# A change to a kernel

A Trainium2 kernel in raw Bass. Each change is traced through the code before it is run; then its result is given, and at the end why.

## The inputs

The reference program's inputs, by name, type and shape:

~~~text
x: float32 [32, 128, 128]
ctx_1024: float32 [32, 77, 128]
L0_attn_Wq: float32 [1024, 128]
L0_attn_Wk: float32 [1024, 128]
L0_attn_Wv: float32 [1024, 128]
L0_attn_Wg: float32 [8, 128]
L0_attn_bg: float32 [8]
L0_attn_Wdl: float32 [96, 128]
L0_attn_Lparam: float32 [8, 12]
L0_attn_Wo: float32 [128, 1024]
L0_attn_ln_g: float32 [128]
L0_attn_ln_b: float32 [128]
L0_xattn_Wq: float32 [128, 128]
L0_xattn_bq: float32 [128]
L0_xattn_Wk: float32 [128, 128]
L0_xattn_bk: float32 [128]
L0_xattn_Wv: float32 [128, 128]
L0_xattn_bv: float32 [128]
L0_xattn_Wo: float32 [128, 128]
L0_xattn_bo: float32 [128]
L0_ffn_norm_weight: float32 [128]
L0_ffn_gate_w: float32 [8, 128]
L0_ffn_w1: float32 [8, 256, 128]
L0_ffn_b1: float32 [8, 256]
L0_ffn_w2: float32 [8, 128, 256]
L0_ffn_b2: float32 [8, 128]
L1_attn_Wqkv: float32 [384, 128]
L1_attn_Wout: float32 [128, 128]
L1_attn_Wpos: float32 [16, 4]
L1_attn_coeffs: float32 [4, 101]
L1_xattn_ln_gamma: float32 [128]
L1_xattn_ln_beta: float32 [128]
L1_xattn_w_q: float32 [128, 1024]
L1_xattn_w_kv: float32 [128, 2048]
L1_xattn_w_out: float32 [1024, 128]
L1_xattn_b_out: float32 [128]
L1_xattn_gate: float32 [1]
L1_ffn_router_w: float32 [16, 128]
L1_ffn_gate_up_proj: float32 [16, 128, 256]
L1_ffn_down_proj: float32 [16, 128, 128]
L1_ffn_shared_gate_w: float32 [512, 128]
L1_ffn_shared_up_w: float32 [512, 128]
L1_ffn_shared_down_w: float32 [128, 512]
~~~

## The kernel

This version passes the check below. Parts that the changes do not touch are left out, as marked.

~~~python
from collections import namedtuple
from contextlib import ExitStack
import numpy as np
import concourse.bass as bass
from concourse import mybir
F32 = mybir.dt.float32
BF16 = mybir.dt.bfloat16
U32 = mybir.dt.uint32
I32 = mybir.dt.int32
ALU = mybir.AluOpType
ACT = mybir.ActivationFunctionType
AX = mybir.AxisListType
P = 128
BATCH = 32
T = 128
D = 128
M = 77
G = 4
# ... lines 19 to 34 left out
        self.engine, self.semaphore, self.i, self.per_group, self.links = engine, semaphore, i, per_group, 0
# ... lines 36 to 44 left out
class Core:
# ... lines 46 to 53 left out
        self.ident = self.sbuf("ident", [P, P])
# ... lines 55 to 57 left out
        self.bank = ctx.enter_context(nc.psum_tensor("bank", [P, 8, 512], F32))
    def sbuf(self, name, shape, dtype=F32):
        return self.ctx.enter_context(self.nc.sbuf_tensor(name, shape, dtype))
# ... lines 61 to 63 left out
    def semaphore(self, name):
# ... lines 65 to 78 left out
    def __init__(self, core, sbuf, name, eps=LN_EPS):
        self.core, self.nc, self.eps = core, core.nc, eps
# ... lines 81 to 110 left out
class Norm(Moments):
# ... lines 112 to 129 left out
    def xnT_by_scalar(self, act, i, bank):
        act.wait_ge(self.flipped, at(i, 1, 1))
        self.nc.scalar.copy(self.xnT[:, :], bank[:, :]).then_inc(self.xnT_ready, 1)
class Weights:
    def __init__(self, core):
        self.core, self.loads, self.landed, self.count = core, [], {}, {}
    def load(self, stage, name, shape, source, dtype=F32):
        if stage not in self.landed:
            self.landed[stage] = self.core.ctx.enter_context(self.core.nc.semaphore(f"{stage}_weights_landed"))
# ... lines 139 to 143 left out
    def start_loads(self, sp, wanted):
        for stage, tile, source in self.loads:
            if wanted(stage):
                sp.dma_start(tile[tuple(slice(None) for _ in tile.shape)], source).then_inc(self.landed[stage], 16)
H1 = 8
LEVELS = 8
TB = P // LEVELS
NB = T // TB
# ... lines 152 to 156 left out
PH = 2 * H1
# ... lines 158 to 173 left out
def level_constants():
    band = np.zeros((LEVELS, TB, 2 * T - TB), np.float32)
    for b in range(TB):
        for c in range(2 * T - TB):
            distance = b - (c - (T - TB))
# ... lines 179 to 182 left out
    own = np.tile(np.eye(TB, dtype=np.float32), (LEVELS, 1))
    return band.reshape(P, 2 * T - TB), upto, own
def decay_constants():
    row = np.arange(ROWS)
    copy, n, h = row // PH, row % PH // H1, row % H1
    of_batch = (n[:, None] == np.arange(2)[None, :]).astype(np.float32)
    of_head = (h[:, None] == np.arange(H1)[None, :]).astype(np.float32)
    sign = np.where(copy < PARTS, -1.0, np.where(row < KEY_ROW, 0.0, 1.0)).astype(np.float32)
    part = copy % 4
    before = np.stack([-(part >= 1).astype(np.float32), -(part >= 2).astype(np.float32)], axis=1)
    return np.concatenate([of_batch, of_head * sign[:, None], before], axis=1)
def stage1_weights(w, a):
    heads = "(h s) d -> s h d"
    w.s1_wq = w.load("s1_fold", "w_s1_q", [P, H1, D], a["s1_wq"].rearrange(heads, s=P))
    w.s1_wk = w.load("s1_fold", "w_s1_k", [P, H1, D], a["s1_wk"].rearrange(heads, s=P))
    w.s1_wv = w.load("s1_fold", "w_s1_v", [P, H1, D], a["s1_wv"].rearrange(heads, s=P))
    w.s1_woT = w.load("s1_fold", "w_s1_oT", [P, H1, D], a["s1_woT"].rearrange(heads, s=P))
# ... lines 200 to 203 left out
    w.band = w.load("s1", "w_band", [P, 2 * T - TB], a["band"])
    w.upto = w.load("s1_first", "w_upto", [P, T], a["upto"])
    w.own = w.load("s1", "w_own", [P, TB], a["own"])
    w.s1_rows = w.load("s1_first", "w_s1_rows", [ROWS, 2 + H1 + 2], a["s1_rows"])
def stage1(nc, core, w, a, scratch, bias_dram, waits, following):
    with ExitStack() as local:
        def sbuf(name, shape, dtype=F32):
            return local.enter_context(nc.sbuf_tensor(name, shape, dtype))
# ... lines 212 to 224 left out
        qk = sbuf("s1_qk", [P, H1, D])
        vo = sbuf("s1_vo", [P, H1, D])
        qT = sbuf("s1_qT", [P, 3, NB, H1, TB])
        v = sbuf("s1_v", [P, 3, H1 * D])
        raw = sbuf("s1_raw", [P, G, 1 + LEVELS, H1])
        pre = sbuf("s1_pre", [P, 1 + LEVELS, G, H1])
        log = sbuf("s1_log", [P, 1 + LEVELS, G, H1])
        rates = sbuf("s1_rates", [P, 2, COPIES, PH])
        soft = sbuf("s1_soft", [P, LEVELS, G, H1])
        lam = sbuf("s1_lam", [P, 2, NB, G, H1])
        level = sbuf("s1_level", [P, 2, NB, H1, TB])
# ... lines 236 to 245 left out
        sem = core.plain_semaphore
        constants_ready = sem("s1_constants_ready")
# ... lines 248 to 253 left out
        parts_ready = sem("s1_parts_ready")
        columns_ready = sem("s1_columns_ready")
        moving_ready = sem("s1_moving_ready")
# ... lines 257 to 263 stand in the diff
        rstd_ready = sem("s1_rstd_ready")
        shift_ready = sem("s1_shift_ready")
        xn_ready = sem("s1_xn_ready")
# ... lines 267 to 271 left out
        soft_ready = sem("s1_soft_ready")
        spilled = sem("s1_spilled")
        lam_landed = sem("s1_lam_landed")
# ... lines 275 to 292 left out
        bank = core.bank
        LEVEL, SCORE, OUT = 2, 4, 6
        waits.update(x_of=lambda engine, g: engine.wait_ge(x_ready, g + 1),
                     memory=lambda engine: engine.wait_ge(out_done, BATCH),
# ... lines 297 to 303 stand in the diff
        reversed_bias = (w.s1_wv, w.s1_woT)
        place = {}
        def take(*user):
            place[user] = len(place)
# ... lines 308 to 313 stand in the diff
        def group_at(step, phase):
# ... lines 315 to 320 stand in the diff
                    take("decay", u)
            if 0 <= step + 1 < BATCH:
# ... lines 323 to 325 left out
            if group_at(step, TURN) is not None:
                take("xnT", group_at(step, TURN))
            if group_at(step, SMALLS) is not None:
                take("small", group_at(step, SMALLS))
            if group_at(step, SOFT) is not None:
                take("sums", group_at(step, SOFT))
# ... lines 332 to 339 left out
        def _(sp):
# ... lines 341 to 345 left out
            def rearrange_levels(g):
                sp.wait_ge(soft_ready, g + 1)
                if g:
                    sp.wait_ge(lam_landed, g * 16 * LEVELS)
                sp.dma_start(scratch[:, :, :], soft[:, :, :, :].rearrange("p l n h -> p l (n h)")).then_inc(spilled, 16)
# ... lines 351 to 359 stand in the diff
                sp.wait_ge(bias_spilled, 16)
                for k in range(2):
# ... lines 362 to 366 left out
            w.start_loads(sp, lambda stage: stage == "s1_fold")
# ... lines 368 to 387 left out
        def _(pool):
            def rstd_of(g):
                pool.wait_ge(moments_ready, g + 1)
                nc.gpsimd.tensor_tensor(variance[:, :], moments[:, g % 2, :, 1], core.eps[LN_EPS][:, :],
                                        ALU.add).then_inc(variance_ready, 1)
                pool.wait_ge(variance_ready, g + 1)
                if g >= 2:
                    pool.wait_ge(xn_ready, g - 1)
                nc.gpsimd.tensor_tensor(rstd[:, g % 2, :], variance[:, :], core.minus_half[:, :],
                                        ALU.pow).then_inc(rstd_ready, 1)
            def level_of(b):
                g, n = b // G, b % G
                pool.wait_ge(lam_landed, (g + 1) * 16 * LEVELS)
                if b >= 2:
                    pool.wait_ge(level_done, max(early_of(b - 2), late_of(b - 2)) + 1)
                nc.gpsimd.tensor_tensor(
                    level[:, b % 2, :, :, :],
                    lam[:, g % 2, :, n, :].unsqueeze(3).to_broadcast([P, NB, H1, TB]),
                    w.own[:, :].unsqueeze(1).unsqueeze(1).to_broadcast([P, NB, H1, TB]),
                    ALU.mult).then_inc(level_ready, 1)
            def operands_of(j):
                pool.wait_ge(parts_ready, j // 2 + 1)
                pool.wait_ge(w.landed["s1_first"], w.count["s1_first"])
# ... lines 411 to 413 left out
                shape = [KEY_ROW, NB, H1, TB]
                nc.gpsimd.tensor_tensor(
                    moving[rows, j % 2, :, :].rearrange("p f (a h b) -> p (f a) h b", h=H1, b=TB),
                    parts[rows, j % 2, :].rearrange("p (a b) -> p a b", b=TB).unsqueeze(2).to_broadcast(shape),
# ... lines 418 to 439 left out
            nc.gpsimd.memset(core.ident[:, :], 0.0).then_inc(constants_ready, 1)
            pool.wait_ge(constants_ready, 1)
            nc.gpsimd.affine_select(out=core.ident[:, :], in_=core.ident[:, :], compare_op=ALU.not_equal, fill=1.0, base=0,
# ... lines 443 to 450 stand in the diff
                    operands_of((step - OPERANDS) // 2)
                if group_at(step, G + 1) is not None:
                    rstd2_of(group_at(step, G + 1))
                if group_at(step, G + 2) is not None:
# ... lines 455 to 460 left out
        def _(act):
            def xn_of(g):
                act.wait_ge(shift_ready, g + 1)
                if g >= 3:
                    act.wait_ge(y_ready, G * (g - 2))
                for n in range(G):
                    last = nc.scalar.activation(xn[:, g % 3, n, :], core.x[:, g * G + n, :], ACT.Identity,
                                                bias=shift[:, g % 2, n:n + 1], scale=rstd[:, g % 2, n:n + 1])
                last.then_inc(xn_ready, 1)
# ... lines 470 to 478 left out
            def keep_q(b, c):
# ... lines 480 to 482 left out
                nc.scalar.copy(qT[:, b % 3, :, c * (H1 // 2):(c + 1) * (H1 // 2), :].rearrange("p a h b -> p h a b"),
                               bank[:, ring_bank("q", b, c), :].rearrange("p (h a b) -> p h a b", a=NB,
                                                                          b=TB)).then_inc(drained, 1)
            def keep_v(b, c):
# ... lines 487 to 489 left out
                nc.scalar.copy(v[:, b % 3, c * 512:(c + 1) * 512],
                               bank[:, ring_bank("v", b, c), :]).then_inc(drained, 1)
            def keep_xnT(g):
# ... lines 493 to 495 left out
                nc.scalar.copy(xnT[:, g % 3, :], bank[:, ring_bank("xnT", g), :]).then_inc(drained, 1)
            def keep_small(g):
# ... lines 498 to 500 left out
                nc.scalar.copy(raw[:, :, :, :].rearrange("p n l h -> p (n l h)"),
                               bank[:, ring_bank("small", g), 0:G * SMALL]).then_inc(drained, 1)
            def logs_of(g):
                act.wait_ge(magnitude_ready, g + 1)
                nc.scalar.activation(log[:, :, :, :], log[:, :, :, :], ACT.Exp).then_inc(exp_ready, 1)
                act.wait_ge(exp_ready, g + 1)
                nc.scalar.activation(log[:, :, :, :], log[:, :, :, :], ACT.Ln, bias=1.0).then_inc(log_ready, 1)
            def keep_sums(g):
                act.wait_ge(filled, place["sums", g] + 1)
                if g:
                    act.wait_ge(parts_ready, g)
                nc.scalar.copy(sums[:, :, :].rearrange("p j t -> p (j t)"),
# ... lines 513 to 519 stand in the diff
                nc.scalar.copy(by_head, bank[0:H, ring_bank("by_head", 0), 0:SPAN]).then_inc(drained, 1)
            def keep_bias(k):
# ... lines 522 to 527 stand in the diff
                    for u in units_of(step):
                        decay_of(u)
                    for u in units_of(step):
# ... lines 531 to 536 left out
                if group_at(step, TURN) is not None:
                    keep_xnT(group_at(step, TURN))
                if group_at(step, SMALLS) is not None:
# ... lines 540 to 555 stand in the diff
                    following.by_scalar(act, "keys")
                    following.by_scalar(act, "flip")
                if step == BATCH:
# ... lines 559 to 569 stand in the diff
                dve.wait_ge(x_landed[g % 2], (g // 2 + 1) * 16)
                for n in range(G):
                    last = nc.vector.bn_stats(stats[:, n, :], core.x[:, g * G + n, :])
                last.then_inc(stats_ready, 1)
                dve.wait_ge(stats_ready, g + 1)
                core.hold_vector()
                if g >= 2:
                    dve.wait_ge(shift_ready, g - 1)
                for n in range(G):
                    last = nc.vector.bn_aggr(moments[:, g % 2, n, :], stats[:, n, :])
                last.then_inc(moments_ready, 1)
            def shift_of(g):
                dve.wait_ge(rstd_ready, g + 1)
                if g >= 2:
                    dve.wait_ge(xn_ready, g - 1)
                nc.vector.scalar_tensor_tensor(shift[:, g % 2, :], moments[:, g % 2, :, 0], -1.0,
                                               rstd[:, g % 2, :], ALU.mult, ALU.mult).then_inc(shift_ready, 1)
            def magnitude_of(g):
                dve.wait_ge(drained, place["small", g] + 1)
                if g == 0:
                    dve.wait_ge(w.landed["s1_first"], w.count["s1_first"])
                nc.vector.tensor_tensor(
                    pre[:, :, :, :].rearrange("p l n h -> p n l h"), raw[:, :, :, :],
                    w.s1_bias[:, :].rearrange("p (l h) -> p l h", h=H1).unsqueeze(1).to_broadcast(
                        [P, G, 1 + LEVELS, H1]), ALU.add).then_inc(pre_ready, 1)
                dve.wait_ge(pre_ready, g + 1)
                nc.vector.scalar_tensor_tensor(log[:, :, :, :], pre[:, :, :, :], -1.0, pre[:, :, :, :], ALU.mult,
                                               ALU.min).then_inc(magnitude_ready, 1)
            def soft_of(g):
                dve.wait_ge(log_ready, g + 1)
# ... lines 600 to 605 stand in the diff
                    last = nc.vector.scalar_tensor_tensor(
                        rates[:, j, :, :], pre[:, 0, n, :].rearrange("p n h -> p (n h)").unsqueeze(1).to_broadcast(shape),
# ... lines 608 to 615 stand in the diff
                    rows = slice(0, KEY_ROW)
                    for early, to in ((True, TH), (False, T)):
                        nc.vector.tensor_copy(columns_of(rows, k, early),
                                              of_batch[rows, :].unsqueeze(2).to_broadcast([KEY_ROW, 2, to]))
                    rows = slice(KEY_ROW, ROWS)
                    nc.vector.tensor_copy(
                        moving[rows, k, :, :].rearrange("p f (a h b) -> p (f a) h b", h=H1, b=TB),
                        of_head[rows, :].unsqueeze(1).unsqueeze(3).to_broadcast(
                            [ROWS - KEY_ROW, NB, H1, TB])).then_inc(rows_ready, 1)
# ... lines 625 to 637 left out
            def columns_of_keys(j):
                dve.wait_ge(parts_ready, j // 2 + 1)
                if j >= 2:
                    dve.wait_ge(filled, place["decay", late_of(2 * j - 3)] + 1)
                rows = slice(KEY_ROW, ROWS)
                for early, to in ((True, TH), (False, T)):
                    shape = [ROWS - KEY_ROW, 2, to]
                    last = nc.vector.tensor_tensor(
                        columns_of(rows, j % 2, early), parts[rows, j % 2, 0:to].unsqueeze(1).to_broadcast(shape),
                        of_batch[rows, :].unsqueeze(2).to_broadcast(shape), ALU.mult)
                last.then_inc(columns_ready, 1)
# ... lines 649 to 655 left out
            def product(b, u, into, rows, t):
                return nc.vector.tensor_tensor(
                    aT[into, b % 2, :, t].rearrange("p h (a b) -> p a h b", b=TB),
                    bank[rows, SCORE + u % 2, :].rearrange("p (a h b) -> p a h b", h=H1, b=TB),
                    weight[rows, u % 2, :].rearrange("p (a h b) -> p a h b", h=H1, b=TB), ALU.mult)
# ... lines 661 to 699 left out
            for step in range(FIRST, LAST):
                if group_at(step, G + 2) is not None:
                    z_of(group_at(step, G + 2))
                if 0 <= step < BATCH:
                    for u in units_of(step):
                        weight_of(u)
                if 2 <= step <= BATCH + 1:
# ... lines 707 to 729 stand in the diff
                if step == BATCH - 4:
                    following.by_vector(dve, "norm")
        @block.tensor
        def _(pe):
            def fill(*user):
# ... lines 735 to 747 stand in the diff
                    pe.wait_ge(constants_ready, 2)
                pe.wait_ge(xn_ready, g + 1)
                for n in range(G):
                    last = nc.tensor.transpose(bank[:, into, n * T:(n + 1) * T], xn[:, g % 3, n, :],
                                               core.ident[:, :])
                last.then_inc(filled, 1)
            def small_of(g):
                into = fill("small", g)
                if g == 0:
                    pe.wait_ge(w.landed["s1_first"], w.count["s1_first"])
# ... lines 758 to 767 left out
                                            rates[:, j, :, :].rearrange("p r c -> p (r c)"), w.upto[:, :],
                                            start=True, stop=True)
                last.then_inc(filled, 1)
# ... lines 771 to 782 stand in the diff
            def logdecay_of(u, into):
                b = batch_of(u)
                j, n = b // 2, b % 2
# ... lines 786 to 797 left out
            def level_part(b, u, a, rows, **position):
                start = T - TB - TB * a
                c = a % (NB // 2)
                return nc.tensor.matmul(
                    bank[rows, LEVEL + u % 2, c * H1 * TB:(c + 1) * H1 * TB],
# ... lines 803 to 843 left out
            def filters():
                into = fill("filtered", 0)
                pe.wait_ge(w.landed["bias"], w.count["bias"])
# ... lines 847 to 853 left out
            def flip_bias(k):
                into = fill("bias", k)
                pe.wait_ge(bias_landed, 32)
                half, first = k // 2, 4 * (k % 2)
# ... lines 858 to 863 stand in the diff
                    for u in units_of(step):
                        level_of(u)
# ... lines 866 to 877 left out
                if group_at(step, TURN) is not None:
                    flip_xn(group_at(step, TURN))
                if group_at(step, SMALLS) is not None:
# ... lines 881 to 891 stand in the diff
                    head_bias()
                if 0 <= step - BIAS < 4:
# ... lines 894 to 906 left out
class Softmax:
    def __init__(self, core, sbuf, name, keys, bias=None, shares=False):
        self.core, self.nc, self.keys, self.bias, self.shares = core, core.nc, keys, bias, shares
# ... lines 910 to 926 left out
    def lower_by_vector(self, dve, i, u):
# ... lines 928 to 935 left out
        if self.bias is None:
# ... lines 937 to 951 left out
    def banks_read(self):
        return self.lowered if self.bias is None else self.biased
# ... lines 954 to 967 left out
    def flip_by_tensor(self, pe, i, u, norm=None):
        nc = self.nc
        pe.wait_ge(self.share_ready if self.shares else self.exp_ready, at(i, U, u + 1))
        for q in (2 * u, 2 * u + 1):
            pe.wait_ge(self.pT_ready, at(i, QUADS, max(q - 1, 0)))
            if norm is not None and q == 2 * NORM_FLIP:
                pe.wait_ge(norm.xnT_ready, at(i + 1, 1, 1))
            for j in range(4):
                last = nc.tensor.transpose(self.core.bank[0:self.keys, FLIP + q % 2, j * T:(j + 1) * T],
                                           self.p[:, u % 2, 4 * (q % 2) + j, :], self.core.ident[:, :])
# ... lines 978 to 1003 left out
def narrow_attention(nc, core, w, s, t, before, stack, ctxT_dram=None, bias=None):
# ... lines 1005 to 1008 left out
    def sbuf(name, shape, dtype=F32):
        return stack.enter_context(nc.sbuf_tensor(s + name, shape, dtype))
# ... lines 1011 to 1027 left out
    def x_at(b, count=1):
# ... lines 1029 to 1034 left out
    sem = core.plain_semaphore
# ... lines 1036 to 1062 left out
    bank = core.bank
# ... lines 1064 to 1073 left out
    for step in range(BATCH + 1):
# ... lines 1075 to 1102 left out
    def by_gpsimd(pool, piece, following=None):
        def rstd_of(g):
            pool.wait_ge(moments_ready, g + 1)
            if g and not cross:
                pool.wait_ge(xn_ready, G * g)
            nc.gpsimd.tensor_scalar(minus_mean[:, :], moments[:, :, 0], -1.0, 0.0, ALU.mult,
                                    ALU.add).then_inc(minus_mean_ready, 1)
            nc.gpsimd.tensor_tensor(variance[:, :], moments[:, :, 1], core.eps[LN_EPS][:, :],
                                    ALU.add).then_inc(variance_ready, 1)
            pool.wait_ge(variance_ready, g + 1)
            nc.gpsimd.tensor_tensor(rstd[:, :], variance[:, :], core.minus_half[:, :],
                                    ALU.pow).then_inc(rstd_ready, 1)
            pool.wait_ge(minus_mean_ready, g + 1)
            pool.wait_ge(rstd_ready, g + 1)
            nc.gpsimd.tensor_tensor(shift[:, :], minus_mean[:, :], rstd[:, :], ALU.mult).then_inc(shift_ready, 1)
# ... lines 1118 to 1137 left out
        if piece == "norm":
            pool.wait_ge(w.landed[s], w.count[s])
# ... lines 1140 to 1180 left out
    def by_scalar(act, piece, following=None):
        def xn_of(g, batches=range(G)):
            act.wait_ge(shift_ready, g + 1)
            if g:
                act.wait_ge(filled, place["xn", g - 1] + 1)
            for n in batches:
                nc.scalar.activation(xn[:, n, :], x_at(g * G + n)[:, 0, :], ACT.Identity,
                                     bias=shift[:, n:n + 1],
                                     scale=rstd[:, n:n + 1]).then_inc(xn_ready, 1)
        def keep_xnT(g):
            act.wait_ge(filled, place["xn", g] + 1)
            nc.scalar.copy(xnT[:, :], bank[:, flip_bank("xn", g), :]).then_inc(drained, 1)
        def keep_k(g):
# ... lines 1194 to 1199 left out
            else:
                nc.scalar.copy(out, into).then_inc(drained, 1)
# ... lines 1202 to 1234 left out
        def keep_bias():
            act.wait_ge(filled, place["bias", 0] + 1)
            nc.scalar.copy(bo[:, :], bank[:, flip_bank("bias", 0), 0:D]).then_inc(drained, 1)
# ... lines 1238 to 1240 left out
        if piece == "keys":
            act.wait_ge(w.landed[s], w.count[s])
# ... lines 1243 to 1254 left out
        for step in range(BATCH + 1):
# ... lines 1256 to 1283 left out
    def by_vector(dve, piece, following=None):
        def moments_of(g):
            before.x_of(dve, g)
            for n in range(G):
                last = nc.vector.bn_stats(stats[:, n, :], x_at(g * G + n)[:, 0, :])
            last.then_inc(stats_ready, 1)
            dve.wait_ge(stats_ready, g + 1)
            core.hold_vector()
            for n in range(G):
                last = nc.vector.bn_aggr(moments[:, n, :], stats[:, n, :])
            last.then_inc(moments_ready, 1)
# ... lines 1295 to 1342 left out
        if piece == "norm":
            moments_of(0)
            if cross:
                dve.wait_ge(w.landed[s], w.count[s])
# ... lines 1347 to 1355 left out
        for step in range(BATCH + 3):
# ... lines 1357 to 1380 left out
    def by_tensor(pe, piece, following=None):
# ... lines 1382 to 1456 left out
        if piece == "keys":
            pe.wait_ge(w.landed[s], w.count[s])
# ... lines 1459 to 1474 left out
        for step in range(BATCH + 3):
# ... lines 1476 to 1505 left out
    def main(following=None):
        nonlocal p, peak, pT, v, ones, inverse, oT
        with ExitStack() as local:
            def late(name, shape):
                return local.enter_context(nc.sbuf_tensor(s + name, shape, F32))
# ... lines 1511 to 1519 left out
            def _(sp):
# ... lines 1521 to 1526 left out
            def _(pool):
                by_gpsimd(pool, "main", following)
            @core.block.scalar
            def _(act):
                by_scalar(act, "main", following)
            @core.block.vector
            def _(dve):
                by_vector(dve, "main", following)
            @core.block.tensor
            def _(pe):
                by_tensor(pe, "main", following)
    after = After(x_of=lambda engine, g: engine.wait_ge(x_ready, G * (g + 1)),
                  memory=lambda engine: engine.wait_ge(x_ready, BATCH), score_banks=None, work_bank=None,
                  gather=None, turns=Turns(place, filled, drained, flip_bank, wait_turn))
# ... lines 1541 to 1590 left out
def stage3(nc, core, w, a, sorted_dram, done_dram, regions_cleared, before, stack):
    def sbuf(name, shape, dtype=F32):
        return stack.enter_context(nc.sbuf_tensor("s3_" + name, shape, dtype))
# ... lines 1594 to 1620 left out
    earlier = sbuf("earlier", [P, P], BF16)
# ... lines 1622 to 1634 left out
    def sem(name):
        return core.ctx.enter_context(nc.semaphore("s3_" + name))
# ... lines 1637 to 1643 left out
    constants_ready = sem("constants_ready")
# ... lines 1645 to 1671 left out
    bank = core.bank
# ... lines 1673 to 1735 left out
    def clear_rows(sp, region, k, done):
        count = (region.stop - region.start) // CLEARINGS3
        piece = sorted_dram[region.start + k * count:region.start + (k + 1) * count, :]
        sp.dma_start(piece.rearrange("(p j) d -> p (j d)", p=P).rearrange("p (r c) -> p r c", c=GT),
                     zero[:, :].unsqueeze(1).to_broadcast([P, count * D // P // GT, GT])).then_inc(done, 16)
# ... lines 1741 to 1764 left out
    def by_gpsimd(pool, piece, following=None):
# ... lines 1766 to 1799 left out
        if piece == 0:
            nc.gpsimd.memset(zero[:, :], 0.0).then_inc(zero_ready, 1)
            pool.wait_ge(w.landed["s6"], w.count["s6"])
# ... lines 1803 to 1805 left out
            nc.gpsimd.tensor_copy(earlier[:, :], w.earlier[:, :]).then_inc(constants_ready, 1)
# ... lines 1807 to 1819 left out
        for step, g in sent_at(18).items():
# ... lines 1821 to 1880 left out
        if step in (1, 2):
            add_part(dve, g, step - 1, 0, G)
    def by_scalar(act, piece, following=None):
# ... lines 1884 to 1923 left out
        def keep_combineT(g):
            act.wait_ge(filled_of("ahead or combine", g), place_of("ahead or combine", g) + 1)
            nc.scalar.copy(combineT[:, :], bank[0:E3, turn_bank("ahead or combine", g), :]).then_inc(drained, 1)
# ... lines 1927 to 1932 left out
        def keep_counts():
            act.wait_ge(filled, turn["counts", 0] + 1)
            nc.scalar.copy(counts[:, :], bank[:, turn_bank("counts", 0), 0:E3]).then_inc(drained, 1)
# ... lines 1936 to 1955 left out
        def keep_hidden(q):
            u = FIRST + q
            hidden_free(u)
            for c in range(CHUNKS):
                act.wait_ge(filled, turn["hidden", q, c] + 1)
                nc.scalar.copy(hT[:, u % 2, c, :], bank[:, turn_bank("hidden", q, c), :]).then_inc(drained, 1)
        if piece in range(BATCH + 1):
# ... lines 1963 to 1971 left out
            if piece in TOKENS_AT:
                act.wait_ge(w.landed["s3"], w.count["s3"])
# ... lines 1974 to 2021 left out
    def by_vector(dve, piece, following=None):
        def moments_of(g):
            before.x_of(dve, g)
            if g:
                dve.wait_ge(moments_ready, g)
            for n in range(G):
                last = nc.vector.bn_stats(stats[:, n, :], core.x[:, g * G + n, :])
            last.then_inc(stats_ready, 1)
            dve.wait_ge(stats_ready, g + 1)
            core.hold_vector()
            for n in range(G):
                last = nc.vector.bn_aggr(moments[:, g, n, :], stats[:, n, :])
            last.then_inc(moments_ready, 1)
        def route(g):
# ... lines 2036 to 2056 left out
            if g >= DENSE:
# ... lines 2058 to 2061 left out
                if j == 0:
                    dve.wait_ge(constants_ready, 1)
# ... lines 2064 to 2166 left out
        if piece in range(BATCH + 3):
            if piece % G == 3 and piece > G:
                moments_of(piece // G - 1)
            if piece in CHOSEN_AT:
                g = CHOSEN_AT[piece]
                if g == DENSE:
                    dve.wait_ge(w.landed["s3"], w.count["s3"])
                    dve.wait_ge(w.landed["s6"], w.count["s6"])
# ... lines 2175 to 2181 left out
        dve.wait_ge(w.landed["s3"], w.count["s3"])
        dve.wait_ge(w.landed["s6"], w.count["s6"])
# ... lines 2184 to 2215 left out
    def by_tensor(pe, piece, following=None):
# ... lines 2217 to 2328 left out
        if piece in range(BATCH + 1):
            for name, g in ROUTED_AT[piece]:
                pe.wait_ge(w.landed["s3"], w.count["s3"])
# ... lines 2332 to 2341 left out
        pe.wait_ge(w.landed["s3"], w.count["s3"])
# ... lines 2343 to 2393 left out
    def main(following):
        nonlocal b1_all, b2_all, h, padded, ends, starts, gaps, passed, skipped, owner, owners, owners_index, pairs, pairs_index
        nonlocal place, done
        with ExitStack() as local:
            def late(name, shape, dtype=F32):
                return local.enter_context(nc.sbuf_tensor("s3_" + name, shape, dtype))
# ... lines 2400 to 2416 left out
            def _(sp):
                by_sync(sp)
            @core.block.gpsimd
            def _(pool):
                by_gpsimd(pool, "main", following)
            @core.block.scalar
            def _(act):
                by_scalar(act, "main", following)
            @core.block.vector
            def _(dve):
                by_vector(dve, "main", following)
            @core.block.tensor
            def _(pe):
# ... lines 2430 to 2438 left out
    after = After(x_of=x_of, memory=lambda engine: engine.wait_ge(core.set_back, 1),
                  score_banks=lambda pe: pe.wait_ge(hT_ready, CHUNKS * UNITS3),
                  work_bank=lambda pe: pe.wait_ge(out_used, LAST), gather=gather,
                  spent=lambda pool: pool.wait_ge(out_used, FIRST + QUADS3), results=late_results)
# ... lines 2443 to 2449 left out
    before = row[None, :] - np.arange(TAPS)[:, None]
# ... lines 2451 to 2501 left out
def stage5(nc, core, w, ctxT_dram, route, x_from):
    with ExitStack() as local:
        def sbuf(name, shape, dtype=F32):
            return local.enter_context(nc.sbuf_tensor(name, shape, dtype))
# ... lines 2506 to 2513 left out
        vo = w.bias
# ... lines 2515 to 2525 left out
        sem = core.plain_semaphore
# ... lines 2527 to 2551 left out
        bank = core.bank
# ... lines 2553 to 2559 left out
        for step in range(BATCH + 1):
# ... lines 2561 to 2576 left out
        FOLDS = 4
# ... lines 2578 to 2582 left out
        def _(sp):
# ... lines 2584 to 2592 left out
        def _(pool):
            x_from(pool)
            pool.wait_ge(w.landed["s5"], w.count["s5"])
            pool.wait_ge(w.landed["s6"], w.count["s6"])
            nc.gpsimd.memset(ctx[:, :, :, 0:LEFT], 0.0)
            nc.gpsimd.memset(ctx[:, :, :, LEFT + M:WIDE], 0.0).then_inc(cleared, 1)
            def rstd_of(g, which):
                k = 2 * g + which
                pool.wait_ge(moments_ready, k + 1)
                nc.gpsimd.tensor_tensor(variance[:, :], moments[:, which, :, 1], core.eps[LN_EPS][:, :],
                                        ALU.add).then_inc(variance_ready, 1)
                pool.wait_ge(variance_ready, k + 1)
                nc.gpsimd.tensor_tensor(rstd[:, which, :], variance[:, :], core.minus_half[:, :],
                                        ALU.pow).then_inc(rstd_ready, 1)
# ... lines 2607 to 2637 left out
        def _(act):
            x_from(act)
            act.wait_ge(w.landed["s5"], w.count["s5"])
            act.wait_ge(w.landed["s6"], w.count["s6"])
# ... lines 2642 to 2647 left out
            def keep_key(g, h):
# ... lines 2649 to 2651 left out
                nc.scalar.copy(kT[:, g % 2, h, :], bank[:, ring_bank("k", g, h), 0:GM]).then_inc(drained, 1)
# ... lines 2653 to 2671 left out
            for k in range(FOLDS):
                act.wait_ge(keys_folded, k + 1)
                nc.scalar.activation(folded(kq, k), fold_bank(k), ACT.Copy, scale=float(DH5) ** -0.5).then_inc(kq_ready, 1)
# ... lines 2675 to 2697 left out
        def _(dve):
            x_from(dve)
            dve.wait_ge(w.landed["s5"], w.count["s5"])
            dve.wait_ge(w.landed["s6"], w.count["s6"])
            def moments_of(g, which, source):
                k = 2 * g + which
                for n in range(G):
                    last = nc.vector.bn_stats(stats[:, n, :], source(n))
                last.then_inc(stats_ready, 1)
                dve.wait_ge(stats_ready, k + 1)
                core.hold_vector()
                for n in range(G):
                    last = nc.vector.bn_aggr(moments[:, which, n, :], stats[:, n, :])
                last.then_inc(moments_ready, 1)
            def xn_of(g):
                dve.wait_ge(rstd_ready, 2 * g + 1)
                for n in range(G):
                    nc.vector.tensor_scalar(xn[:, n, :], core.x[:, g * G + n, :], moments[:, 0, n, 0:1],
                                            rstd[:, 0, n:n + 1], ALU.subtract, ALU.mult).then_inc(xn_ready, 1)
                dve.wait_ge(xn_ready, G * (g + 1))
                moments_of(g, 1, lambda n: xn[:, n, :])
# ... lines 2719 to 2762 left out
            for k in range(FOLDS):
# ... lines 2764 to 2766 left out
                nc.vector.tensor_copy(folded(vo, k), fold_bank(FOLDS + k)).then_inc(vo_ready, 1)
# ... lines 2768 to 2787 left out
        def _(pe):
            x_from(pe)
            pe.wait_ge(w.landed["s5"], w.count["s5"])
            pe.wait_ge(w.landed["s6"], w.count["s6"])
            def fold(k, left, right, folded):
                for pair in range(H // 4):
                    for e in range(2):
                        c, rows = H // 4 * k + pair, slice(DH5 * e, DH5 * (e + 1))
                        last = nc.tensor.matmul(fold_bank(2 * k + e)[:, pair, :], left[rows, c % PAIRS, :],
                                                right[rows, c % PAIRS, :], start=True, stop=True,
                                                tile_position=(DH5 * e, 0))
                        if pair == H // 4 - 1:
                            last.then_inc(folded, 1)
# ... lines 2801 to 2826 left out
            def scores_of(b):
                g, n = b // G, b % G
                pe.wait_ge(drained, max(place["xn", g], place["k", g, H - 1]) + 1)
                if b == 0:
                    pe.wait_ge(vo_ready, FOLDS)
# ... lines 2832 to 2862 left out
            pe.wait_ge(kq_ready, FOLDS)
# ... lines 2864 to 2901 left out
    w.earlier = w.load("s6", "w_earlier", [P, P], a["earlier"])
# ... lines 2903 to 2905 left out
class Routing:
    def __init__(self, core, w, stack, sorted_dram, regions_cleared):
        self.core, self.nc, self.w, self.sorted_dram = core, core.nc, w, sorted_dram
        self.regions_cleared = regions_cleared
        def sbuf(name, shape, dtype=F32):
            return stack.enter_context(core.nc.sbuf_tensor("s6_" + name, shape, dtype))
        def sem(name):
            return core.plain_semaphore("s6_" + name)
# ... lines 2914 to 2928 left out
        self.earlier = sbuf("earlier", [P, P], BF16)
        self.before = sbuf("before", [P, BATCH, E6])
# ... lines 2931 to 2934 left out
        self.constants_ready = sem("constants_ready")
# ... lines 2936 to 2973 left out
    def constants_by_gpsimd(self):
# ... lines 2975 to 2977 left out
        self.nc.gpsimd.tensor_copy(self.earlier[:, :], self.w.earlier[:, :]).then_inc(self.constants_ready, 1)
    def by_vector(self, dve, step):
        nc, w = self.nc, self.w
        for g, k in self.phases(step):
# ... lines 2982 to 3001 left out
            if k == 4:
# ... lines 3003 to 3024 left out
                if g == 0:
                    dve.wait_ge(self.constants_ready, 1)
# ... lines 3027 to 3073 left out
    def by_scalar(self, act, step):
        nc, bank, ring = self.nc, self.core.bank, self.ring
        for g, k in self.phases(step):
            if k == 2:
                act.wait_ge(ring.filled, ring.place["xnT", g] + 1)
                nc.scalar.copy(self.xnT(g), bank[:, ring.bank("xnT", g), :]).then_inc(ring.drained, 1)
# ... lines 3080 to 3096 left out
        nc, bank, ring = self.nc, self.core.bank, self.ring
# ... lines 3098 to 3127 left out
def stage6(nc, core, w, route, out, sorted_dram, done_dram, x_from):
    with ExitStack() as local:
        def sbuf(name, shape, dtype=F32):
            return local.enter_context(nc.sbuf_tensor(name, shape, dtype))
# ... lines 3132 to 3152 left out
        sem = core.plain_semaphore
# ... lines 3154 to 3167 left out
        bank, ring = core.bank, route.ring
# ... lines 3169 to 3182 left out
        for step in range(BATCH + 2, LAST):
# ... lines 3184 to 3199 left out
        def _(sp):
# ... lines 3201 to 3224 left out
        def _(pool):
# ... lines 3226 to 3239 left out
        def _(act):
# ... lines 3241 to 3247 left out
            def keep_rows(q):
# ... lines 3249 to 3251 left out
                nc.scalar.copy(rowsT[:, q % 2, :], bank[:, ring.bank("rows", q), :]).then_inc(ring.drained, 1)
# ... lines 3253 to 3259 left out
            def keep_hidden(q):
# ... lines 3261 to 3263 left out
                nc.scalar.copy(hiddenT[:, q % 2, :], bank[:, ring.bank("hidden", q), :]).then_inc(ring.drained, 1)
# ... lines 3265 to 3290 left out
        def _(dve):
# ... lines 3292 to 3395 left out
        def _(pe):
# ... lines 3397 to 3522 left out
def program(nc, a, out):
    scratch = nc.dram_tensor("lam_scratch", [P, LEVELS, G * H1], F32, kind="Internal").ap()
# ... lines 3525 to 3527 left out
    with ExitStack() as ctx:
        core = Core(nc, ctx)
# ... lines 3530 to 3538 left out
        with nc.Block() as block:
# ... lines 3540 to 3544 left out
            stage1(nc, core, w, a, scratch, bias_dram, waits, second)
# ... lines 3546 to 3560 left out
            def _(sp):
                for stage in w.landed:
                    sp.wait_ge(w.landed[stage], w.count[stage])
# ... lines 3564 to 3573 left out
~~~

## The check

Each version is built for the chip and then run in the instruction-level simulator with its race detector on. The run must end, and the outputs must be finite and agree with the reference within bounds. A version can fail by a data race, a semaphore race, a deadlock, NaN or inf, wrong values, a read of memory that it has not written, or a refusal by the build. The simulator fills memory that was never written with NaN and refuses most reads of bytes that still belong to an earlier tile.

## Change 1, to the kernel above

~~~diff
--- before.py
+++ after.py
@@ -257,7 +257,8 @@
         bias_spilled = sem("s1_bias_spilled")
         bias_landed = sem("s1_bias_landed")
         fold_done = sem("s1_fold_done")
-        fold_kept = sem("s1_fold_kept")
+        qk_kept = sem("s1_qk_kept")
+        vo_kept = sem("s1_vo_kept")
         stats_ready = sem("s1_stats_ready")
         moments_ready = sem("s1_moments_ready")
         variance_ready = sem("s1_variance_ready")
@@ -297,7 +298,8 @@
                      score_banks=lambda pe: pe.wait_ge(aT_ready, UNITS1),
                      work_bank=lambda pe: pe.wait_ge(y_ready, BATCH))
         FIRST, LAST = -2 * G, BATCH + 3
-        FOLD, FOLDS = 2, 5
+        FOLD, FOLDS, WARM = 2, 4, 6
+        WARMING = 40
         FILTERED, BY_HEAD, BIAS = 10, 11, 22
         filtered = w.s1_wq[0:FILTERS, 0:2, :].rearrange("p k d -> p (k d)")[:, 0:SPAN]
         by_head = w.s1_wk[0:H, 0:2, :].rearrange("p k d -> p (k d)")[:, 0:SPAN]
@@ -308,6 +310,10 @@
         def ring_bank(*user):
             return RINGED[place[user] % len(RINGED)]
         of_batch, of_head = w.s1_rows[:, 0:2], w.s1_rows[:, 2:2 + H1]
+        def lam_rows(g, l):
+            return lam[l * TB:(l + 1) * TB, g % 2, :, :, :].rearrange("b a n h -> b a (n h)")
+        def scratch_rows(l):
+            return scratch[:, l, :].rearrange("(a b) c -> b a c", b=TB)
         def columns_of(rows, k, early):
             columns = stationary[rows, k, 0:2 * TH] if early else stationary[rows, k, 2 * TH:]
             return columns.rearrange("p (n t) -> p n t", n=2)
@@ -315,6 +321,10 @@
             g, rest = divmod(step - phase, G)
             return g if rest == 0 and 0 <= g < GROUPS else None
         NORM, SCALE, TURN, SMALLS, MAGNITUDE, SOFT, OPERANDS = -8, -7, -6, -5, -4, -3, -2
+        def normed_at(step):
+            return 1 if step == TURN else group_at(step, NORM) if step != NORM + G else None
+        def scaled_at(step):
+            return 1 if step == MAGNITUDE else group_at(step, SCALE) if step != SCALE + G else None
         for step in range(FIRST, LAST):
             if 0 <= step < BATCH:
                 for u in units_of(step):
@@ -351,9 +361,8 @@
                 sp.wait_ge(spilled, (g + 1) * 16)
                 if g >= 2:
                     sp.wait_ge(level_ready, G * (g - 1))
-                for l in range(LEVELS):
-                    sp.dma_start(lam[l * TB:(l + 1) * TB, g % 2, :, :, :].rearrange("b a n h -> b a (n h)"),
-                                 scratch[:, l, :].rearrange("(a b) c -> b a c", b=TB)).then_inc(lam_landed, 16)
+                for l in range(LEVELS if g else LEVELS // 2):
+                    sp.dma_start(lam_rows(g, l), scratch_rows(l)).then_inc(lam_landed, 16)
             def spread_bias():
                 sp.wait_ge(drained, place["by_head", 0] + 1)
                 sp.dma_start(bias_dram[:, :], by_head).then_inc(bias_spilled, 16)
@@ -443,8 +452,8 @@
                                     pattern=[[-1, P]], channel_multiplier=1).then_inc(constants_ready, 1)
             nc.gpsimd.memset(aT[:, :, :, 0:TH], 0.0).then_inc(corner_cleared, 1)
             for step in range(FIRST, LAST):
-                if group_at(step, NORM) is not None:
-                    rstd_of(group_at(step, NORM))
+                if normed_at(step) is not None:
+                    rstd_of(normed_at(step))
                 if 0 <= step + 1 < BATCH:
                     level_of(step + 1)
                 if step % 2 == 0 and 0 <= step - OPERANDS < BATCH:
@@ -513,7 +522,7 @@
                                bank[0:ROWS, ring_bank("sums", g), 0:2 * T]).then_inc(drained, 1)
             def keep_filtered():
                 act.wait_ge(filled, place["filtered", 0] + 1)
-                act.wait_ge(fold_kept, H1)
+                act.wait_ge(fold_done, FOLDS)
                 nc.scalar.copy(filtered, bank[0:FILTERS, ring_bank("filtered", 0), 0:SPAN]).then_inc(drained, 1)
             def keep_by_head():
                 act.wait_ge(filled, place["by_head", 0] + 1)
@@ -522,6 +531,14 @@
                 act.wait_ge(filled, place["bias", k] + 1)
                 nc.scalar.copy(w.bias[:, 4 * k:4 * k + 4, :].rearrange("p h t -> p (h t)"),
                                bank[:, ring_bank("bias", k), :]).then_inc(drained, 1)
+            def keep_vo(c):
+                act.wait_ge(fold_done, 2 * c + 2)
+                nc.scalar.copy(vo[:, 4 * c:4 * c + 4, :].rearrange("p h d -> p (h d)"),
+                               bank[:, FOLD + 2 * c + 1, :]).then_inc(vo_kept, 1)
+            def load_last_levels():
+                act.wait_ge(spilled, 16)
+                for l in range(LEVELS // 2, LEVELS):
+                    nc.scalar.dma_start(lam_rows(0, l), scratch_rows(l)).then_inc(lam_landed, 16)
             nc.scalar.preload_act_table_set("natural_log_exp_and_others")
             for step in range(FIRST, LAST):
                 if 0 <= step < BATCH:
@@ -540,16 +557,20 @@
                     keep_small(group_at(step, SMALLS))
                 if group_at(step, SOFT) is not None:
                     keep_sums(group_at(step, SOFT))
+                if step == SOFT:
+                    keep_vo(0)
+                    load_last_levels()
+                    keep_vo(1)
                 if step == FILTERED:
                     keep_filtered()
                 if step == BY_HEAD:
                     keep_by_head()
                 if 0 <= step - BIAS < 4:
                     keep_bias(step - BIAS)
-                if group_at(step, SCALE) is not None:
-                    xn_of(group_at(step, SCALE))
                 if group_at(step, MAGNITUDE) is not None:
                     logs_of(group_at(step, MAGNITUDE))
+                if scaled_at(step) is not None:
+                    xn_of(scaled_at(step))
                 if step == BATCH - 3:
                     following.by_scalar(act, "norm")
                 if step == BATCH - 1:
@@ -559,11 +580,11 @@
                     following.by_scalar(act, "queries")
         @block.vector
         def _(dve):
-            def fold_keep(h):
-                dve.wait_ge(fold_done, h + 1)
-                into = FOLD + h % FOLDS
-                nc.vector.tensor_scalar(qk[:, h, :], bank[:, into, 0:D], float(D) ** -0.5, None, ALU.mult)
-                nc.vector.tensor_copy(vo[:, h, :], bank[:, into, D:2 * D]).then_inc(fold_kept, 1)
+            def keep_qk(c):
+                dve.wait_ge(fold_done, 2 * c + 1)
+                nc.vector.tensor_scalar(qk[:, 4 * c:4 * c + 4, :].rearrange("p h d -> p (h d)"),
+                                        bank[:, FOLD + 2 * c, :], float(D) ** -0.5, None,
+                                        ALU.mult).then_inc(qk_kept, 1)
             def moments_of(g):
                 if g == 0:
                     dve.wait_ge(constants_ready, 2)
@@ -600,6 +621,8 @@
                 if g:
                     dve.wait_ge(filled, place["sums", g - 1] + 1)
                     dve.wait_ge(spilled, g * 16)
+                nc.vector.scalar_tensor_tensor(soft[:, :, :, :], pre[:, 1:, :, :], 0.0, log[:, 1:, :, :], ALU.max,
+                                               ALU.add).then_inc(soft_ready, 1)
                 shape = [P, COPIES, PH]
                 for j in range(2):
                     n = slice(2 * j, 2 * j + 2)
@@ -608,8 +631,6 @@
                         0.0, log[:, 0, n, :].rearrange("p n h -> p (n h)").unsqueeze(1).to_broadcast(shape),
                         ALU.max, ALU.add)
                 last.then_inc(rates_ready, 1)
-                nc.vector.scalar_tensor_tensor(soft[:, :, :, :], pre[:, 1:, :, :], 0.0, log[:, 1:, :, :], ALU.max,
-                                               ALU.add).then_inc(soft_ready, 1)
             def constant_rows():
                 dve.wait_ge(w.landed["s1_first"], w.count["s1_first"])
                 for k in range(2):
@@ -707,23 +728,27 @@
                     y_of(step - 2)
                 if group_at(step, G + 1) is not None:
                     moments2_of(group_at(step, G + 1))
-                if group_at(step, NORM) is not None:
-                    moments_of(group_at(step, NORM))
-                if group_at(step, SCALE) is not None:
+                if normed_at(step) is not None:
+                    moments_of(normed_at(step))
+                if group_at(step, SCALE) is not None and step != SCALE + G:
                     shift_of(group_at(step, SCALE))
-                if step == SCALE:
+                if step == TURN:
                     constant_rows()
+                    shift_of(1)
+                if step == OPERANDS:
+                    keep_qk(0)
                 if group_at(step, OPERANDS) is not None:
                     parts_of(group_at(step, OPERANDS))
-                if step % 2 == 0 and 0 <= step - OPERANDS < BATCH:
+                if step % 2 == 0 and 0 < step - OPERANDS < BATCH:
                     columns_of_keys((step - OPERANDS) // 2)
                 if group_at(step, MAGNITUDE) is not None:
                     magnitude_of(group_at(step, MAGNITUDE))
                 if group_at(step, SOFT) is not None:
                     soft_of(group_at(step, SOFT))
-                if step == SOFT:
-                    for h in range(H1):
-                        fold_keep(h)
+                if step == OPERANDS:
+                    keep_qk(1)
+                if step == OPERANDS:
+                    columns_of_keys(0)
                 if 0 <= step < BATCH:
                     for u in units_of(step):
                         aT_of(u)
@@ -735,13 +760,13 @@
                 if place[user] >= len(RINGED):
                     pe.wait_ge(drained, place[user] - len(RINGED) + 1)
                 return ring_bank(*user)
-            def fold(h):
-                into = FOLD + h % FOLDS
-                if h >= FOLDS:
-                    pe.wait_ge(fold_kept, h - FOLDS + 1)
-                nc.tensor.matmul(bank[:, into, 0:D], w.s1_wq[:, h, :], w.s1_wk[:, h, :], start=True, stop=True)
-                nc.tensor.matmul(bank[:, into, D:2 * D], w.s1_wv[:, h, :], w.s1_woT[:, h, :], start=True,
-                                 stop=True).then_inc(fold_done, 1)
+            def fold(k):
+                left, right = (w.s1_wv, w.s1_woT) if k % 2 else (w.s1_wq, w.s1_wk)
+                for j in range(4):
+                    h = k // 2 * 4 + j
+                    last = nc.tensor.matmul(bank[:, FOLD + k, j * D:(j + 1) * D], left[:, h, :], right[:, h, :],
+                                            start=True, stop=True)
+                last.then_inc(fold_done, 1)
             def flip_xn(g):
                 into = fill("xnT", g)
                 if g == 0:
@@ -771,12 +796,16 @@
             def query_of(b, c):
                 into = fill("q", b, c)
                 pe.wait_ge(drained, place["xnT", b // G] + 1)
+                if b == 0:
+                    pe.wait_ge(qk_kept, c + 1)
                 for k in range(H1 // 2):
                     last = nc.tensor.matmul(bank[:, into, k * T:(k + 1) * T], qk[:, c * (H1 // 2) + k, :],
                                             xnT[:, b // G % 3, b % G * T:(b % G + 1) * T], start=True, stop=True)
                 last.then_inc(filled, 1)
             def value_of(b, c):
                 into = fill("v", b, c)
+                if b == 0:
+                    pe.wait_ge(vo_kept, c + 1)
                 nc.tensor.matmul(bank[:, into, :], xnT[:, b // G % 3, b % G * T:(b % G + 1) * T],
                                  vo[:, c * (H1 // 2):(c + 1) * (H1 // 2), :].rearrange("p h d -> p (h d)"),
                                  start=True, stop=True).then_inc(filled, 1)
@@ -858,6 +887,9 @@
                 nc.tensor.matmul(bank[:, into, :], w.flip[:, :],
                                  reversed_bias[half][:, first:first + 4, :].rearrange("p h t -> p (h t)"), start=True,
                                  stop=True).then_inc(filled, 1)
+            pe.wait_ge(constants_ready, 2)
+            for _ in range(WARMING):
+                nc.tensor.transpose(bank[:, WARM, 0:P], core.ident[:, :], core.ident[:, :])
             for step in range(FIRST, LAST):
                 if 0 <= step < BATCH:
                     logdecays_of(step)
@@ -881,11 +913,12 @@
                     small_of(group_at(step, SMALLS))
                 if group_at(step, SOFT) is not None:
                     sums_of(group_at(step, SOFT))
+                if step == MAGNITUDE:
+                    pe.wait_ge(w.landed["s1_fold"], w.count["s1_fold"])
+                    fold(0)
                 if step == SOFT:
-                    pe.wait_ge(w.landed["s1_fold"], w.count["s1_fold"])
-                    for h in range(H1):
-                        fold(h)
-                    pe.wait_ge(fold_kept, H1)
+                    for k in range(1, FOLDS):
+                        fold(k)
                 if step == FILTERED:
                     filters()
                 if step == BY_HEAD:
~~~

### Trace

1. The hunks, in order.
- 257: semaphore `fold_kept` becomes `qk_kept` and `vo_kept`.
- 297: `FOLDS` goes 5→4; `WARM = 6` and `WARMING = 40` are new.
- 308: `lam_rows` and `scratch_rows` name the two DMA operands.
- 315: `normed_at` and `scaled_at` move group 1.
- 351: SP loads only levels 0..3 for g=0.
- 443: Pool uses `normed_at`.
- 513/522: `keep_filtered` waits on `fold_done`; new `keep_vo` and `load_last_levels` on ScalarE.
- 540: ScalarE calls them at SOFT; `logs_of` goes before `xn_of`.
- 559: `keep_qk` replaces `fold_keep`.
- 600/608: `soft` is computed before `rates`.
- 707: VectorE order changes.
- 735: `fold(k)` fills banks 2..5.
- 771: waits in `query_of` and `value_of`.
- 858: forty transposes into bank 6.
- 881: fold(0) at MAGNITUDE, folds 1..3 at SOFT, the final wait removed.

2. Schedule functions. With NORM=-8 and G=4, `normed_at` gives step -8→0, -6→1 and -4→None (`NORM + G`), then 0→2, 4→3. `scaled_at` gives -7→0, -4→1, -3→None, 1→2. VectorE `shift_of` gives -7→0, -6→1 explicitly, -3 excluded, 1→2. Each group appears once on Pool, ScalarE and VectorE, in rising order, so the counters `moments_ready`, `rstd_ready`, `shift_ready` and `xn_ready` still count groups.

3. Does early group 1 overwrite `stats` or `variance`? `shift_of(0)` at -7 waits `rstd_ready` 1, which follows the pow of group 0, which follows `moments_ready` 1. So bn_aggr(0) has finished with `stats`, and pow(0) with `variance`, before `moments_of(1)` begins. `moments`, `rstd` and `shift` take slot 1, and `xn[:, 1]` is fresh. For g=2, `dve.wait_ge(shift_ready, g - 1)` and `pool.wait_ge(xn_ready, g - 1)` need 1, met at -7. No hazard here.

4. Can group 1 block? VectorE at -6 runs moments_of(1), constant_rows, shift_of(1). shift_of(1) needs `rstd_ready` 2, and Pool at -6 needs only `moments_ready` 2. ScalarE at -4 runs logs_of(0), which needs `magnitude_ready` 1 from VectorE at -4, then xn_of(1) with `shift_ready` 2 from -6. Formerly moments_of(1) already stood ahead of `magnitude_of(0)`; the only thing it newly precedes is `constant_rows`, whose printed wait is a weight load. The load code of x is left out; nothing printed makes it depend on `rows_ready`. No cycle.

5. Fold arithmetic. k=0: heads 0..3 of wq/wk into bank 2; k=1: heads 0..3 of wv/woT into bank 3; k=2: heads 4..7 into bank 4; k=3: bank 5. Each bank gets four 128-column fp32 outputs, 512 in all, exactly 2 KiB. Does `start=True` on the second matmul spoil the first? The Trainium skill's page on PSUM says it clears written-bits over the bank, not data; each product is a single matmul, so nothing accumulates afterwards. `fold_done` counts 1..4. `keep_qk(c)` waits 2c+1 (1, 3) and reads banks 2, 4; `keep_vo(c)` waits 2c+2 (2, 4) and reads banks 3, 5. Counts and banks agree. VectorE and ScalarE may both read PSUM, and writes go to fp32 SBUF.

6. What did `pe.wait_ge(fold_kept, H1)` protect? First, qk and vo before use: `query_of(0, c)` now waits `qk_kept` c+1 and `value_of(0, c)` waits `vo_kept` c+1; c=0 reads heads 0..3 and c=1 reads 4..7, matching the copies. Second, banks 2..5 before reuse: LEVEL is 2, 3 and SCORE is 4, 5. `level_of(u)` starts at step 0. The ring takes under `if 0 <= step + 1 < BATCH:` put batch 0's next-step work at step -1; the body is left out. If those are q and v, TensorE has met `qk_kept` 2 and `vo_kept` 2 before step 0.

7. A second check for these banks: level(0) also depends on `level_ready`, hence on `lam_landed` 128, hence on ScalarE's `load_last_levels`, issued after keep_vo(0). Issue is not completion, so this alone proves little for bank 3. For scores, the q operands of batch 0 must exist, and both halves carry waits on `qk_kept`. The placement of the value matmul rests on the left-out lines; the visible loop shape supports step -1.

8. Third, weight buffers reused: `filtered` overwrites `w.s1_wq`. `act.wait_ge(fold_done, FOLDS)` is 4, the end of every fold read. `by_head` overwrites `w.s1_wk` later on the same ScalarE stream. SP's bias loads into wv/woT follow `drained` of by_head, which is behind that wait. Closed.

9. ScalarE at SOFT: keep_sums(0), keep_vo(0), `act.wait_ge(spilled, 16)`, four DMAs, keep_vo(1). TensorE at -3 runs sums_of(0), then folds 1..3 without waits apart from weights at -4. The spill needs `soft_ready` 1 from VectorE `soft_of(0)` at -3, which needs `log_ready` 1 from ScalarE at -4. No wait leads back to ScalarE at -3: VectorE's keep_qk(0) stands at -2, after soft_of(0). No deadlock.

10. `lam_landed` now gets increments from two queues. For g=0: 4×16 from SP plus 4×16 from ScalarE = 128. Can a wait be met by a mixture? The waits are 128(g+1) in level_of and 128g in rearrange_levels. SP waits 128 before spilling g=1, so no later increment exists until all eight landed. The Trainium skill's DMA page warns against shared counts on partial values; here only the total is awaited. `spilled` 16 is likewise unambiguous, since spill 1 follows 128. Writes are partitions 0..63 and 64..127, disjoint. Scratch is rewritten only after 128, so ScalarE's reads are done. Closed.

11. `soft` before `rates`: both read pre and log, both complete on the same in-order engine. `soft` is overwritten after `spilled` g*16, `rates` after `filled` of sums g-1; both waits still precede. `rates_ready` remains on the last rates instruction.

12. VectorE at -2: keep_qk(0), parts_of(0), keep_qk(1), columns_of_keys(0). The loop condition `0 < step - OPERANDS` drops only j=0, restored explicitly. `parts_ready` 1 is issued earlier on the same engine. Fold counts 1 and 3 come from TensorE at -3. Closed.

13. Warm-up: `constants_ready` 2 follows Pool's affine_select, so `core.ident` is written. The output is fp32 into bank 6, columns 0..127. Nobody reads it, and the OUT matmuls come much later on TensorE, whose PSUM writes land in issue order. The old five fold banks 2..6 already covered bank 6, so it was free at this time.

14. Semaphore growth is one name; space is unchanged. The riskiest access is TensorE's first reuse of banks 2..5 after the removed wait. The `qk_kept` and `vo_kept` waits for batch 0 close it, with the left-out step placement as remaining doubt. The split `lam_landed` comes next and closes by totals. No fault was established, so the forecast is that the version passes.

Verdict before the run: it passes the check (chance of passing: 84 in 100).

### Result

The version passed the check. It also gave the right result on a Trainium2 chip.

## Why change 1 passed

A near version failed with a data race:

~~~text
PsumBankConflict: PSUM bank conflict (core 0): Activation READ(bank) and the earlier DVE READ(bank) both use PSUM bank 2, partitions 0-31, and nothing orders them: the earlier instruction is DVE instruction #32 and engine Activation is only synchronized with DVE instructions through #31.
[cut]
~~~

From that version to this one (the hunks that bear on the fault; 8 others are left out):

~~~diff
--- before.py
+++ after.py
@@ -299,5 +299,5 @@
                      work_bank=lambda pe: pe.wait_ge(y_ready, BATCH))
         FIRST, LAST = -2 * G, BATCH + 3
-        FOLD, FOLDS = 2, 5
+        FOLD, FOLDS, WARM = 2, 4, 6
         WARMING = 40
         FILTERED, BY_HEAD, BIAS = 10, 11, 22
@@ -532,7 +532,8 @@
                 nc.scalar.copy(w.bias[:, 4 * k:4 * k + 4, :].rearrange("p h t -> p (h t)"),
                                bank[:, ring_bank("bias", k), :]).then_inc(drained, 1)
-            def keep_vo(h):
-                act.wait_ge(fold_done, h + 1)
-                nc.scalar.copy(vo[:, h, :], bank[:, FOLD + h % FOLDS, D:2 * D]).then_inc(vo_kept, 1)
+            def keep_vo(c):
+                act.wait_ge(fold_done, 2 * c + 2)
+                nc.scalar.copy(vo[:, 4 * c:4 * c + 4, :].rearrange("p h d -> p (h d)"),
+                               bank[:, FOLD + 2 * c + 1, :]).then_inc(vo_kept, 1)
             def load_last_levels():
                 act.wait_ge(spilled, 16)
@@ -582,7 +581,8 @@
         @block.vector
         def _(dve):
-            def keep_qk(h):
-                dve.wait_ge(fold_done, h + 1)
-                nc.vector.tensor_scalar(qk[:, h, :], bank[:, FOLD + h % FOLDS, 0:D], float(D) ** -0.5, None,
+            def keep_qk(c):
+                dve.wait_ge(fold_done, 2 * c + 1)
+                nc.vector.tensor_scalar(qk[:, 4 * c:4 * c + 4, :].rearrange("p h d -> p (h d)"),
+                                        bank[:, FOLD + 2 * c, :], float(D) ** -0.5, None,
                                         ALU.mult).then_inc(qk_kept, 1)
             def moments_of(g):
@@ -763,12 +761,11 @@
                     pe.wait_ge(drained, place[user] - len(RINGED) + 1)
                 return ring_bank(*user)
-            def fold(h):
-                into = FOLD + h % FOLDS
-                if h >= FOLDS:
-                    pe.wait_ge(qk_kept, h - FOLDS + 1)
-                    pe.wait_ge(vo_kept, h - FOLDS + 1)
-                nc.tensor.matmul(bank[:, into, 0:D], w.s1_wq[:, h, :], w.s1_wk[:, h, :], start=True, stop=True)
-                nc.tensor.matmul(bank[:, into, D:2 * D], w.s1_wv[:, h, :], w.s1_woT[:, h, :], start=True,
-                                 stop=True).then_inc(fold_done, 1)
+            def fold(k):
+                left, right = (w.s1_wv, w.s1_woT) if k % 2 else (w.s1_wq, w.s1_wk)
+                for j in range(4):
+                    h = k // 2 * 4 + j
+                    last = nc.tensor.matmul(bank[:, FOLD + k, j * D:(j + 1) * D], left[:, h, :], right[:, h, :],
+                                            start=True, stop=True)
+                last.then_inc(fold_done, 1)
             def flip_xn(g):
                 into = fill("xnT", g)
~~~

The easiest break is the fold results being evacuated by two engines at once. The near version put one head's two products in one bank: `fold(h)` wrote `0:D` and `D:2 * D` of `FOLD + h % FOLDS`. VectorE's `keep_qk(h)` then read the first columns and ScalarE's `keep_vo(h)` the others. Both waited only for the same `fold_done` count, so nothing ordered the two reads.

The message names an Activation read and an earlier DVE read, instruction #32, of bank 2, partitions 0-31. With `FOLD, FOLDS = 2, 5`, bank 2 held heads 0 and 5; the pair is likely a `keep_qk` and a `keep_vo`.

The deciding rule is on the Trainium skill's PSUM page: two engines on one bank and quadrant collide even when both only read, disjoint columns included. The message agrees.

Here `fold(k)` sorts products by reader. Even k goes to banks 2 and 4, read by VectorE through `bank[:, FOLD + 2 * c, :]`. Odd k goes to banks 3 and 5, read by ScalarE through `bank[:, FOLD + 2 * c + 1, :]`. Four banks hold all eight heads, so no bank is refilled during the fold, and each reader waits for its own count. In the earlier passing kernel VectorE alone read both halves.

The trace in hindsight. The forecast was right. Step 5 decided it: "Counts and banks agree". It set out the disjoint banks, but noted only that both engines may read PSUM and did not state the rule on two readers.

Step 12 is false in "Fold counts 1 and 3 come from TensorE at -3": `fold(0)` runs at MAGNITUDE, step -4, so count 1 comes at -4 and count 3 at -3.

Steps 6 and 7 rested on the left-out placement of batch 0's query and value work. Steps 4 and 8 leaned on left-out load lines. Step 13 took bank 6 to be free from the old fold's use of it, with the ring banks unseen. The pass settles these in the simulator, and the reported chip run gave the right result.

To carry over. When the evacuation of PSUM results is split between VectorE and ScalarE, check that no bank and quadrant is read by both without an order, even at disjoint columns.
